# A change to a kernel

A Trainium2 kernel in raw Bass. Each change is traced through the code before it is run; then its result is given, and at the end why.

## The inputs

From the reference program:

~~~python
kernel_name = 'mk_gps_d1_gnn_r8_4fe827'
~~~

The reference program's inputs, by name, type and shape:

~~~text
x: float32 [6250, 512]
src: int32 [100000]
dst: int32 [100000]
L0_gnn_W1: float32 [512, 512]
L0_gnn_b1: float32 [512]
L0_gnn_W2: float32 [512, 512]
L0_gnn_b2: float32 [512]
L0_mix_w_qkv: float32 [512, 1536]
L0_mix_w_proj: float32 [512, 512]
L0_mix_b_proj: float32 [512]
L0_ffn_Wr_sp: float32 [512, 8]
L0_ffn_br_sp: float32 [8]
L0_ffn_Wr_fq: float32 [512, 8]
L0_ffn_br_fq: float32 [8]
L0_ffn_Ws1: float32 [512, 256]
L0_ffn_bs1: float32 [256]
L0_ffn_Ws2: float32 [256, 512]
L0_ffn_bs2: float32 [512]
L0_ffn_W1_sp: float32 [8, 512, 256]
L0_ffn_b1_sp: float32 [8, 256]
L0_ffn_W2_sp: float32 [8, 256, 512]
L0_ffn_b2_sp: float32 [8, 512]
L0_ffn_W1_fq: float32 [8, 512, 256]
L0_ffn_b1_fq: float32 [8, 256]
L0_ffn_W2_fq: float32 [8, 256, 512]
L0_ffn_b2_fq: float32 [8, 512]
~~~

## The kernel

This version passes the check below. Parts that the changes do not touch are left out, as marked.

~~~python
from contextlib import ExitStack
import concourse.bass as bass
from concourse import mybir
F32 = mybir.dt.float32
F16 = mybir.dt.float16
I32 = mybir.dt.int32
ALU = mybir.AluOpType
ACT = mybir.ActivationFunctionType
X = mybir.AxisListType.X
P = 128
N = 6250
D = 512
KC = D // P
TILES = -(-N // P)
ROWS = TILES * P
TAIL = N - (TILES - 1) * P
CHUNK = 7
CHUNKS = TILES // CHUNK
# ... lines 19 to 32 left out
PBANKS = 3
E = 8
BANKS = 2
EE = E * BANKS
TB = TILES * BANKS
# ... lines 38 to 48 stand in the diff
CREDIT_F = CHUNK
CREDIT_SH = 1
CONSTS = 13
PLAN_TOUCH = 4
PLAN_KNOWN = 19
# ... lines 54 to 56 left out
ROUTE_HOT = 8
WGIN = 4
WMIX = 9
AHEAD = 3
# ... lines 61 to 67 stand in the diff
    def done(self, instruction):
        instruction.then_inc(self.sem, 1)
        self.count += 1
    def wait(self):
        self.engine.wait_ge(self.sem, self.count)
    def then(self, instruction):
        self.done(instruction)
        self.wait()
# ... lines 76 to 78 left out
def gps_layer(nc, x, src, dst, w1, b1, w2, b2, w_qkv, w_proj, b_proj, wr_sp, br_sp, wr_fq, br_fq,
              ws1, bs1, ws2, bs2, w1_sp, b1_sp, w2_sp, b2_sp, w1_fq, b1_fq, w2_fq, b2_fq, out):
    with ExitStack() as ctx:
# ... lines 82 to 87 left out
        base_rows = nc.dram_tensor("base_rows", (ROWS, D), F32).ap()
# ... lines 89 to 91 left out
        slot_y = nc.dram_tensor("slot_y", (SLOT_TILES * P, D), F32).ap()
        AGG = TILES * D
        arena = sb("arena", [P, AGG + KC * 3 * D + KC * D], F32)
        work = sb("work", [P, 14848], F32)
        agg = arena[:, 0:AGG]
        def part(tensor, at, shape, dt=F32):
            n = 1
            for s in shape:
                n *= s
            words = n // 2 if dt == F16 else n
            assert at + words <= tensor.shape[1], (at, shape)
            ap = tensor[:, at:at + words]
            if dt != F32:
                ap = ap.bitcast(dt)
            if len(shape) == 2:
                ap = ap.rearrange("p (a b) -> p a b", a=shape[0])
            if len(shape) == 3:
                ap = ap.rearrange("p (a b c) -> p a b c", a=shape[0], b=shape[1])
            return ap
# ... lines 111 to 118 left out
        ones32 = sb("ones32", [P, P], F32)
# ... lines 120 to 203 left out
        gate = part(work, 8564, [TB])
        before = part(work, 3724, [TILES * EE])
# ... lines 206 to 208 left out
        n_tiles = part(work, 6860, [EE])
        tile_end = part(work, 6876, [EE])
# ... lines 211 to 214 left out
        expert_f = part(work, 7202, [SLOT_TILES])
        first_best = part(work, 7314, [E])
        tile_bound = part(work, 7322, [TILES])
        wide = part(work, 0, [SLOT_TILES, EE])
        slot_i = part(work, 8336, [TB], I32)
        weight_at = part(work, 8434, [P], I32)
        bias_at = part(work, 9456, [P], I32)
        gates = part(work, 8672, [TILES, EE])
        stage = [part(work, 512 * k, [D]) for k in range(CHUNK)]
        slot_now = part(work, 9584, [CHUNK * BANKS], I32)
        b1_all = part(work, 3584, [EE * FF])
        sx = [part(work, 512 * k, [D]) for k in range(UNROLL)]
        sx_t = [part(work, 2048 + 512 * k, [KC, P]) for k in range(2)]
# ... lines 228 to 239 stand in the diff
        pads_set, pads_written, ends_in = sem("pads_set"), sem("pads_written"), sem("ends_in")
        plan_own = sem("plan_own")
        touch_summed, at_summed = sem("touch_summed"), sem("at_summed")
        win_in, edge_turned, edge_ready = sem("win_in"), sem("edge_turned"), sem("edge_ready")
# ... lines 244 to 261 left out
        o_landed = [sem(f"o_landed{k}") for k in range(CHUNK)]
# ... lines 263 to 277 left out
        we_landed, b1_landed = sem("we_landed"), sem("b1_landed")
        sx_landed = [sem(f"sx_landed{k}") for k in range(UNROLL)]
        sx_turned, sx_t_ready, e_up, e_biased = sem("sx_turned"), sem("sx_t_ready"), sem("e_up"), sem("e_biased")
        e_act, e_turned, he_t_ready, e_down, e_out = (
            sem("e_act"), sem("e_turned"), sem("he_t_ready"), sem("e_down"), sem("e_out"))
        b2_landed, y_idx_ready, gates_ready = sem("b2_landed"), sem("y_idx_ready"), sem("gates_ready")
        g_turned, g_t_ready, g_done, f_own, f_ready = (
            sem("g_turned"), sem("g_t_ready"), sem("g_done"), sem("f_own"), sem("f_ready"))
        out_stored = [sem(f"out_stored{k}") for k in range(CHUNK)]
        pool_mark, act_mark, dve_mark, sp_mark = sem("pool_mark"), sem("act_mark"), sem("dve_mark"), sem("sp_mark")
        ye_stored = [base_stored, qkv_stored]
        YE_FROM = 16 * TILES
        SCATTER_FROM = 16 * TILES
        scattered = row_in[0:CHUNK]
# ... lines 292 to 298 stand in the diff
        def weight_tiles(w):
            return w.rearrange("(c p) n -> p c n", p=P)
        def spread(ap, n):
            return ap.unsqueeze(2).broadcast_to([ap.shape[0], ap.shape[1], n])
# ... lines 303 to 305 left out
        def _(sp):
            def hold(sem, value):
                if not isinstance(value, int) or value > 0:
                    sp.wait_ge(sem, value)
                    sp.sem_inc(sp_mark, 1)
            agg_tiles = agg.rearrange("p (t d) -> p t d", t=TILES)
            with sp.Fori(0, CHUNKS - 1) as c:
                sp.dma_start(agg_tiles[:, bass.ds(c * CHUNK, CHUNK), :],
# ... lines 314 to 316 left out
                sp.sem_inc(x_ready, 1)
# ... lines 318 to 323 left out
            sp.wait_ge(x_landed, 16 * (CHUNKS + 1))
            sp.sem_inc(x_ready, 1)
            sp.dma_start(wqkv_sb, weight_tiles(w_qkv)).then_inc(wqkv_landed, 16)
            sp.dma_start(wproj_sb, weight_tiles(w_proj)).then_inc(wqkv_landed, 16)
            with sp.Fori(0, CHUNKS) as c:
# ... lines 329 to 333 left out
                sp.sem_inc(pair_free, 1)
            sp.dma_start(slot_x[2 * TILES * P:, :].rearrange("(t p) d -> p t d", p=P),
                         repeat(zero32[:, :], SLOT_TILES - 2 * TILES)).then_inc(zeros_stored, 16)
            sp.wait_ge(seg_done, CREDIT_SEG)
            sp.dma_start(pair_in, xn_pair[0:P, :].rearrange("p (h d) -> p h d", h=2)).then_inc(pair_landed, 16)
            with sp.Fori(0, TILES) as i:
# ... lines 340 to 350 left out
                sp.sem_inc(qkv_free, 1)
# ... lines 352 to 365 left out
            with nc.allow_non_contiguous_dma(reason="bias columns, a few hundred words"):
# ... lines 367 to 375 left out
                for to, of in loads:
                    sp.dma_start(to, of).then_inc(wmix_landed, 16)
# ... lines 378 to 383 left out
            def mix_load(t, last=False):
                if not isinstance(t, int) or t > 0:
                    hold(q_turned, t)
                    sp.dma_start(q_in, qkv_rows[rows_of(t), 0:D]).then_inc(q_landed, 16)
# ... lines 388 to 390 left out
                else:
                    sp.dma_start(x_in, x[rows_of(t), :]).then_inc(xr_landed, 16)
# ... lines 393 to 400 left out
            def base_store(t):
                hold(base_ready, t + 2)
                sp.dma_start(base_rows[rows_of(t), :], agg_tile(t)).then_inc(base_stored, 16)
            def weights_load(b, e):
                wa, wb = ((w1_sp, w2_sp), (w1_fq, w2_fq))[b]
                at = e * EXPERT_W + b * (E * EXPERT_W)
                sp.dma_start(arena[:, bass.ds(at, KC * FF)].rearrange("p (c n) -> p c n", c=KC),
                             wa[bass.ds(e, 1)].rearrange("a (c p) n -> p (a c) n", p=P)).then_inc(we_landed, 16)
                sp.dma_start(arena[:, bass.ds(at + KC * FF, FC * D)].rearrange("p (c n) -> p c n", c=FC),
                             wb[bass.ds(e, 1)].rearrange("a (c p) n -> p (a c) n", p=P)).then_inc(we_landed, 16)
            over = EXPERT_W // D
            with sp.Fori(0, E) as e:
                for k in range(over):
                    base_store(e * over + k)
                hold(base_stored, e * (16 * over) + 16 * over)
                weights_load(0, e)
            with sp.Fori(E * over, TILES) as t:
                base_store(t)
            sp.wait_ge(base_stored, 16 * TILES)
            with sp.Fori(0, E) as e:
                weights_load(1, e)
            for k in range(CHUNK):
                sp.wait_ge(scattered[k], SCATTERED)
            def slot_load(j, k):
                sp.dma_start(sx[k], slot_x[rows_of(j), :]).then_inc(sx_landed[k], 16)
# ... lines 426 to 477 stand in the diff
            made = Steps(pool, consts)
            made.done(pool.memset(ident[:, :], 0.0))
            made.done(pool.memset(ones16[:, :], 1.0))
            made.wait()
            made.done(pool.affine_select(out=ident[:, :], in_=ident[:, :], compare_op=ALU.not_equal, fill=1.0,
                                         base=0, pattern=[[-1, P]], channel_multiplier=1))
            made.done(pool.affine_select(out=prefix16[:, :], in_=ones16[:, :], compare_op=ALU.is_ge, fill=0.0,
                                         base=0, pattern=[[1, P]], channel_multiplier=-1))
            made.done(pool.memset(ones32[:, :], 1.0))
            made.done(pool.iota(count[:, :], [[1, P]], base=0, channel_multiplier=0,
                                allow_small_or_imprecise_dtypes=True))
            made.done(pool.iota(pair_no[:, :], [[P, SETS]], base=0, channel_multiplier=1,
                                allow_small_or_imprecise_dtypes=True))
            made.done(pool.iota(node16[:, :], [[1, P]], base=0, channel_multiplier=0,
                                allow_small_or_imprecise_dtypes=True))
            made.done(pool.memset(eps[:, :], EPS))
            made.done(pool.memset(minus_half[:, :], -0.5))
            made.done(pool.memset(zero16[:, :], 0.0))
            made.done(pool.memset(zero32[:, :], 0.0))
            made.done(pool.memset(never, NEVER))
            assert made.count == CONSTS
# ... lines 499 to 504 stand in the diff
                for to, of in ((win_src, src_win), (win_dst, dst_win)):
                    pool.indirect_dma_start(out=to[:, j, :], out_offset=None, in_=of[:, :],
                                            in_offset=bass.IndirectOffsetOnAxis(ap=win_idx[:, j:j + 1], axis=0),
                                            bounds_check=last_window, oob_is_err=False).then_inc(win_in, 16)
            with pool.Fori(0, CHUNKS) as c:
                pool.wait_ge(hi_done, c + 1)
                pool.sem_inc(pool_mark, 1)
                pair = pairs_out[:, bass.ds((c % 2) * (CHUNK * 2 * D), CHUNK * 2 * D)] \
                    .rearrange("p (t h d) -> p t h d", t=CHUNK, h=2)
                pool.tensor_tensor(pair[:, :, 1, :],
                                   agg[:, bass.ds(c * (CHUNK * D), CHUNK * D)].rearrange("p (t d) -> p t d", t=CHUNK),
                                   pair[:, :, 0, :], ALU.subtract).then_inc(lo_done, 1)
            pool.wait_ge(edge_ready, 4)
            pool.wait_ge(pair_stored, 16 * CHUNKS)
            with pool.Fori(0, TILES) as i:
                for third in range(PER // PBANKS):
                    g0 = third * PBANKS
                    pool.wait_ge(seg_done, i * PER + (g0 + PBANKS))
                    pool.sem_inc(pool_mark, 1)
# ... lines 524 to 527 left out
                    pool.sem_inc(pool_mark, 1)
                    for s in range(2 * g0, 2 * (g0 + PBANKS)):
                        pool.indirect_dma_start(out=rows[:, s, :], out_offset=None, in_=xn_pair[:, :],
                                                in_offset=bass.IndirectOffsetOnAxis(ap=src_now[:, s:s + 1], axis=0),
                                                bounds_check=last_node, oob_is_err=False).then_inc(row_in[s], 16)
            pool.wait_ge(wmix_landed, 16 * WMIX)
            def x_and_bias(t):
                pool.wait_ge(xr_landed, t * 16 + 16)
                wait_from(pool, xa_done, t)
                pool.sem_inc(pool_mark, 1)
                pool.tensor_tensor(x_b, x_in, bproj_row, ALU.add).then_inc(xb_ready, 1)
                pool.wait_ge(var_ready, t + 1)
                pool.sem_inc(pool_mark, 1)
                pool.tensor_tensor(rs_all[:, bass.ds(t, 1)], var2, minus_half[:, :], ALU.pow).then_inc(rs_ready, 1)
            x_and_bias(0)
            with pool.Fori(1, TILES) as t:
                x_and_bias(t)
            pool.wait_ge(zeros_stored, 16 * (TILES + 1))
            with pool.Fori(0, CHUNKS) as c:
                for k in range(CHUNK):
                    pool.wait_ge(staged, c * (2 * CHUNK) + (2 * k + 2))
                    pool.sem_inc(pool_mark, 1)
                    for b in range(BANKS):
                        pool.indirect_dma_start(
                            out=slot_x[:, :],
# ... lines 553 to 570 stand in the diff
                return act.activation(to, of, ACT.Copy, **kw)
            def flat(w):
                return w.rearrange("a b -> (a b)")
            def sixteen(v):
                return v.rearrange("(a b) -> a b", a=16)
# ... lines 576 to 584 left out
            with act.Fori(0, CHUNKS) as c:
# ... lines 586 to 589 left out
                act.sem_inc(act_mark, 1)
# ... lines 591 to 595 left out
            for h in range(2):
                copy(edge_src[:, :, h], bank[4 + h][:, :]).then_inc(edge_ready, 1)
            with act.Fori(0, TILES) as i:
                act.wait_ge(xn_turned, i + 1)
                copy(xn_t.rearrange("p a b -> p (a b)"), bank[0][:, :]).then_inc(xn_t_ready, 1)
# ... lines 601 to 606 left out
                copy(qkv_out[:, 2, :], bank[3][:, :]).then_inc(v_ready, 1)
            act.wait_ge(seg_added, CREDIT_BANK + PAIRS)
            act.wait_ge(wgin_landed, 16 * WGIN)
            def hidden(t):
                wait_from(act, h_turned, t)
                act.sem_inc(act_mark, 1)
                copy(h_now, agg_tile(t)).then_inc(h_ready, 1)
# ... lines 614 to 619 left out
            def turned_hidden(t):
                act.wait_ge(h_turned, t + 1)
                wait_from(act, up_done, t)
                copy(h_t.rearrange("p a b -> p (a b)"), bank[0][:, :]).then_inc(h_t_ready, 1)
# ... lines 624 to 639 left out
            for hp in range(KC):
                copy(mix_w[:, hp, :], bank[4 + hp][:, :], scale=k_sum[:, hp:hp + 1]).then_inc(mixw_ready, 1)
            def turned_q(t):
                act.wait_ge(q_turned, t + 1)
                wait_from(act, att_done, t)
                copy(q_t.rearrange("p a b -> p (a b)"), bank[0][:, :]).then_inc(q_t_ready, 1)
            def turned_xm(t):
                act.wait_ge(xm_turned, t + 1)
                wait_from(act, lg_done, t)
                copy(xm_t.rearrange("p a b -> p (a b)"), bank[5][:, :]).then_inc(xm_t_ready, 1)
# ... lines 650 to 669 left out
            with act.Fori(0, CHUNKS) as c:
                for k in range(CHUNK):
# ... lines 672 to 675 left out
                    copy(xm_t.rearrange("p a b -> p (a b)"), bank[5][:, :]).then_inc(xm_t_ready, 1)
                shared_gelu(c * CHUNK + (CHUNK - 1))
            def turn_slot(j, k):
                act.wait_ge(sx_turned, j + 1)
                copy(sx_t[k % 2].rearrange("p a b -> p (a b)"), bank[k % 2][:, :]).then_inc(sx_t_ready, 1)
# ... lines 681 to 706 stand in the diff
                    copy(gates_t[k][0:EE + 1, :], bank[0][0:EE + 1, 0:P]).then_inc(g_t_ready, 1)
        @block.tensor
        def _(pe):
            def turn(to, tile, n=KC):
                for c in range(n):
                    last = pe.transpose(to[:, c * P:(c + 1) * P], tile[:, c * P:(c + 1) * P], ident[:, :])
                return last
            def product(to, stationary, moving):
                for c, (s, m) in enumerate(zip(stationary, moving)):
                    last = pe.matmul(to, s, m, start=c == 0, stop=c == len(stationary) - 1)
                return last
            pe.wait_ge(consts, CONSTS)
            pe.wait_ge(plan_own, PLAN_TOUCH)
            pe.matmul(bank[0][:, 0:2 * WSLOTS * TILES], ones32[0:WPARTS, :],
                      touch[0:WPARTS].rearrange("p a w n -> p (a w n)"), start=True, stop=True).then_inc(touch_summed, 1)
            pe.wait_ge(plan_own, PLAN_KNOWN)
            for j in range(SETS):
                last = pe.matmul(bank[1][0:1, j * P:(j + 1) * P], agg_off[:, j:j + 1], ident[:, :],
                                 start=True, stop=True)
            last.then_inc(at_summed, 1)
            pe.wait_ge(plan_own, PLAN_STEPS)
            for n, of in enumerate((local, off_tile)):
                for h in range(2):
                    for j in range(SETS):
                        last = pe.transpose(bank[2 + 2 * n + h][:, j * P:(j + 1) * P],
                                            of[:, j, h * P:(h + 1) * P], ident[:, :])
                    last.then_inc(edge_turned, 1)
            pe.wait_ge(wqkv_landed, 32)
            pe.wait_ge(edge_ready, 4)
            with pe.Fori(0, TILES) as i:
                def segment(u):
# ... lines 738 to 742 left out
                    for h in range(2):
                        for half in range(2):
                            last = pe.matmul(to, pick[:, u, h, :], rows[:, 2 * u + h, half * D:(half + 1) * D],
                                             start=h + half == 0, stop=h + half == 2)
                    last.then_inc(seg_done, 1)
# ... lines 748 to 752 left out
                for n, (free, done) in enumerate(((q_less, q_done), (k_ready, k_done), (v_ready, v_done))):
                    pe.wait_ge(free, i + 1)
                    product(bank[1 + n][:, :], [xn_t[:, c, :] for c in range(KC)],
                            [wqkv_sb[:, c, n * D:(n + 1) * D] for c in range(KC)]).then_inc(done, 1)
# ... lines 757 to 761 left out
            for c in range(KC):
                last = pe.matmul(bank[1][:, c * P:(c + 1) * P], ones32[:, :], top_diag[:, c, :], start=True, stop=True)
            last.then_inc(top_spread, 1)
# ... lines 765 to 767 left out
            def context(t, b):
                pe.wait_ge(k_expd, t + 1)
                for hp in range(KC):
# ... lines 771 to 773 left out
                    last = pe.matmul(bank[3][:, hp:hp + 1], ek, ones32[:, 0:1], start=False, stop=True,
                                     skip_group_check=True)
                last.then_inc(kv_used, 1)
# ... lines 777 to 780 left out
            def gin_up(t):
                pe.wait_ge(h_t_ready, t + 1)
                wait_from(pe, up_act, t * KC)
                for m in range(KC):
                    last = product(bank[1][:, m * P:(m + 1) * P], [w1_sb[:, c, m * P:(m + 1) * P] for c in range(KC)],
                                   [h_t[:, c, :] for c in range(KC)])
                last.then_inc(up_done, 1)
# ... lines 788 to 856 left out
            with pe.Fori(0, CHUNKS) as c:
                for k in range(CHUNK):
# ... lines 859 to 865 left out
                    pe.wait_ge(sh_act, t * FC + CREDIT_SH * FC)
                    for m in range(FC):
                        last = product(bank[6][:, m * P:(m + 1) * P],
                                       [ws1_sb[:, n, m * P:(m + 1) * P] for n in range(KC)],
# ... lines 870 to 879 stand in the diff
            def expert_up(j, k):
                at = weights(j)
                pe.wait_ge(sx_t_ready, j + 1)
                product(bank[2 + k % 2][:, 0:FF], [sx_t[k % 2][:, c, :] for c in range(KC)],
                        [arena[:, bass.ds(at + c * FF, FF)] for c in range(KC)]).then_inc(e_up, 1)
            def turn_hidden(j, k):
                pe.wait_ge(e_act, j + 1)
                turn(bank[4 + k % 2], he[k % 2], FC).then_inc(e_turned, 1)
            def expert_down(j, k):
                at = weights(j)
# ... lines 890 to 912 stand in the diff
            with pe.Fori(0, CHUNKS) as c:
                for k in range(CHUNK):
# ... lines 915 to 921 stand in the diff
        def _(dve):
            dve.memset(pad_src, 0).then_inc(pads_set, 1)
            dve.memset(pad_dst, NO_NODE).then_inc(pads_set, 1)
            dve.memset(agg[:, (TILES - 1) * D:], 0.0).then_inc(tail_zeroed, 1)
            dve.sem_inc(pair_free, CREDIT_PAIR)
            dve.sem_inc(seg_added, CREDIT_BANK)
            for s in (q_less, k_ready, v_ready, qkv_free, gin_done, gin_kept):
                dve.sem_inc(s, 1)
            for s, n in ((sh_up, 1), (sh_down, 1), (base_ready, 1), (sh_act, FC)):
                dve.sem_inc(s, n * CREDIT_SH)
            dve.sem_inc(f_ready, CREDIT_F)
            plan = Steps(dve, plan_own)
            dve.wait_ge(consts, CONSTS)
            plan.done(dve.tensor_scalar(bounds[:, 0, :], count[:, 0:TILES], float(P), None, ALU.mult))
            plan.then(dve.tensor_scalar(bounds[:, 1, :], count[:, 0:TILES], float(P), float(P), ALU.mult, ALU.add))
# ... lines 937 to 961 left out
            with dve.Fori(0, CHUNKS) as c:
                dve.wait_ge(x_ready, c + 1)
                dve.sem_inc(dve_mark, 1)
# ... lines 965 to 967 left out
                dve.sem_inc(dve_mark, 1)
# ... lines 969 to 973 left out
                for k in range(CHUNK):
                    dve.tensor_scalar(agg_tile(c * CHUNK + k), agg_tile(c * CHUNK + k), moments[:, k, 0:1],
                                      rstd[:, k:k + 1], ALU.subtract, ALU.mult).then_inc(xn_done, 1)
                dve.wait_ge(xn_done, c * CHUNK + CHUNK)
                dve.sem_inc(dve_mark, 1)
# ... lines 979 to 981 left out
            plan.wait()
# ... lines 983 to 992 left out
            dve.wait_ge(pair_stored, 16 * CHUNKS)
# ... lines 994 to 996 left out
            dve.sem_inc(seg_done, CREDIT_SEG)
            def unpair():
                dve.tensor_tensor(xn_tile, pair_in[:, 0, :], pair_in[:, 1, :], ALU.add).then_inc(xn_ready, 1)
# ... lines 1000 to 1003 left out
            def add(i, u):
# ... lines 1005 to 1008 left out
                dve.tensor_tensor(to, bank[4 + u % PBANKS][:, :], to, ALU.add).then_inc(seg_added, 1)
# ... lines 1010 to 1015 left out
            with dve.Fori(0, TILES) as i:
# ... lines 1017 to 1028 left out
                dve.tensor_reduce(head[:, 1, :], q3, X, ALU.add).then_inc(soft_own, 1)
# ... lines 1030 to 1032 left out
                dve.tensor_tensor(q3, q3, spread(head[:, 2, :], HD), ALU.mult).then_inc(q_ready, 1)
                dve.wait_ge(k_exp, i + 1)
                dve.scalar_tensor_tensor(out=qkv_out[:, 1, :], in0=bank[2][:, :], scalar=0.0, in1=qkv_out[:, 1, :],
                                         op0=ALU.max, op1=ALU.add).then_inc(k_ready, 1)
# ... lines 1037 to 1059 left out
            def keep_gin(t):
                dve.wait_ge(gin_done, t + 2)
                dve.tensor_tensor(agg_tile(t), bank[4][:, :], b2_row, ALU.add).then_inc(gin_kept, 1)
# ... lines 1063 to 1079 left out
            def residual(t):
                dve.wait_ge(att_done, t + 1)
                dve.wait_ge(xb_ready, t + 1)
                dve.tensor_tensor(xa, bank[3][:, :], x_b, ALU.add).then_inc(xa_done, 1)
# ... lines 1084 to 1087 left out
                dve.sem_inc(dve_mark, 1)
                dve.bn_stats(st6, agg_tile(t)).then_inc(ln_own, 1)
                dve.wait_ge(ln_own, t * 3 + 1)
                dve.sem_inc(dve_mark, 1)
                dve.bn_aggr(mv2, st6).then_inc(ln_own, 1)
                dve.wait_ge(ln_own, t * 3 + 2)
                dve.tensor_scalar(var2, mv2[:, 1:2], EPS, None, ALU.add).then_inc(var_ready, 1)
                dve.tensor_copy(mean_all[:, bass.ds(t, 1)], mv2[:, 0:1]).then_inc(ln_own, 1)
# ... lines 1096 to 1110 left out
            route = Steps(dve, route_own)
# ... lines 1112 to 1131 left out
            for h in range(2):
                cols = slice(h * half, (h + 1) * half)
                route.done(dve.tensor_copy(before[:, cols], bank[h][:, 0:half]))
                route.done(dve.tensor_copy(tile_n[:, cols], bank[2 + h][:, 0:half]))
            route.wait()
            dve.sem_inc(counts_read, 2)
            def of_expert(ap, be):
                return ap.rearrange("p (t e) -> p e t", e=EE)[:, be, :]
            for be in range(EE):
                route.done(dve.tensor_tensor_scan(of_expert(tile_inc, be), ones32[:, 0:TILES], of_expert(tile_n, be),
                                                  0.0, ALU.mult, ALU.add))
            route.wait()
            total = tile_inc[:, (TILES - 1) * EE:]
            route.then(dve.tensor_scalar(tile_bound, count[:, 0:TILES], float(P), None, ALU.mult))
# ... lines 1146 to 1152 stand in the diff
            route.then(dve.tensor_tensor(place, place, tile_n, ALU.subtract))
            route.then(dve.tensor_tensor(key, hot, by_expert(place), ALU.mult))
            route.then(dve.tensor_reduce(rank, key, X, ALU.add))
            route.then(dve.tensor_scalar(keep, rank, float(CAP), None, ALU.is_le))
            route.then(dve.tensor_tensor(gate, gate, keep, ALU.mult))
            route.then(dve.tensor_tensor(place.rearrange("p (t e) -> p t e", e=EE),
                                         place.rearrange("p (t e) -> p t e", e=EE), repeat(tile_row, TILES), ALU.add))
            route.then(dve.tensor_tensor(key, hot, by_expert(place), ALU.mult))
            route.then(dve.tensor_reduce(slot_f, key, X, ALU.add))
            route.then(dve.tensor_scalar(slot_i, slot_f, 1.0, None, ALU.subtract))
# ... lines 1163 to 1170 stand in the diff
                dve.wait_ge(scattered[k], c * 32 + SCATTER_FROM)
                dve.tensor_scalar(stage[k], agg_tile(t), mean_all[:, bass.ds(t, 1)], rs_all[:, bass.ds(t, 1)], ALU.subtract, ALU.mult
                                  ).then_inc(staged, 1)
                dve.tensor_copy(slot_now[:, 2 * k:2 * k + 2], slot_i[:, bass.ds(c * (CHUNK * BANKS) + k * BANKS, BANKS)]
                                ).then_inc(staged, 1)
            def keep_base(t):
                dve.wait_ge(sh_down, t + (CREDIT_SH + 1))
                dve.tensor_tensor(agg_tile(t), bank[7][:, :], agg_tile(t), ALU.add).then_inc(base_ready, 1)
            with dve.Fori(0, CHUNKS) as c:
# ... lines 1180 to 1184 left out
            dve.wait_ge(b1_landed, 16 * BANKS)
            def add_bias(j, k):
                at = dve.value_load(bias_at[0:1, bass.ds(j, 1)], min_val=0, max_val=(EE - 1) * FF)
                dve.wait_ge(e_up, j + 1)
                dve.tensor_tensor(he[k % 2], bank[2 + k % 2][:, 0:FF], b1_all[:, bass.ds(at, FF)], ALU.add
                                  ).then_inc(e_biased, 1)
            def turn_hidden(j, k):
                dve.wait_ge(e_turned, j + 1)
                dve.tensor_copy(he_t[k % 2].rearrange("p a b -> p (a b)"), bank[4 + k % 2][:, 0:FF]).then_inc(he_t_ready, 1)
            def result(j, k, stored):
# ... lines 1195 to 1229 stand in the diff
        "L0_ffn_Ws2", "L0_ffn_bs2", "L0_ffn_W1_sp", "L0_ffn_b1_sp", "L0_ffn_W2_sp", "L0_ffn_b2_sp", "L0_ffn_W1_fq",
        "L0_ffn_b1_fq", "L0_ffn_W2_fq", "L0_ffn_b2_fq"]
def kernel(**inputs):
    import numpy as _np
# ... lines 1234 to 1246 left out
~~~

## The check

Each version is built for the chip and then run in the instruction-level simulator with its race detector on. The run must end, and the outputs must be finite and agree with the reference within bounds. A version can fail by a data race, a semaphore race, a deadlock, NaN or inf, wrong values, a read of memory that it has not written, or a refusal by the build. The simulator fills memory that was never written with NaN and refuses most reads of bytes that still belong to an earlier tile.

## Change 1, to the kernel above

~~~diff
--- before.py
+++ after.py
@@ -38,11 +38,15 @@
 FF = 256
 FC = FF // P
 CAP = -(-5 * 32 * 1024 // (4 * E))
-SLOT_TILES = BANKS * (TILES + E - 1)
+BANK_TILES = TILES + E - 1
+SLOT_TILES = BANKS * BANK_TILES
 EXPERT_W = KC * FF + FC * D
 EPS = 1e-5
 NEVER = -1e30
 UNROLL = 4
+STEPS = CHUNK + 1
+LATE = 3
+TURNS = CHUNKS
 CREDIT_PAIR = 2
 CREDIT_SEG = PER
 CREDIT_BANK = PBANKS
@@ -61,7 +65,7 @@
 assert (TILES - 1) % AHEAD == 0 and EXPERT_W % D == 0
 assert TILES == CHUNK * CHUNKS and WROWS == WSLOTS * WPARTS
 assert WINDOWS + TILES - 1 <= PAIRS and PAIRS + PER <= SETS * P and PER % PBANKS == 0
-assert SLOT_TILES <= P and SLOT_TILES % UNROLL == 0
+assert SLOT_TILES <= P and BANK_TILES % UNROLL == 0 and BANK_TILES == TURNS * STEPS
 class Steps:
     def __init__(self, engine, sem):
         self.engine, self.sem, self.count = engine, sem, 0
@@ -228,12 +232,13 @@
         he = [part(work, 3072 + 256 * k, [FF]) for k in range(2)]
         he_t = [part(work, 11920 + 256 * k, [FC, P]) for k in range(2)]
         ye = [part(work, 10896 + 512 * k, [D]) for k in range(2)]
-        y_in = [[part(arena, 1536 * k + 512 * b, [D]) for b in range(BANKS)] for k in range(CHUNK)]
-        o_in = [part(arena, 1536 * k + 1024, [D]) for k in range(CHUNK)]
-        fin = 1536 * CHUNK
+        y_in = [part(arena, 2 * D * k, [D]) for k in range(CHUNK)]
+        o_in = [part(arena, 2 * D * k + D, [D]) for k in range(CHUNK)]
+        fin = 2 * D * CHUNK
         gates_t = [part(arena, fin + P * k, [P]) for k in range(CHUNK)]
         gates_now = [part(arena, fin + P * CHUNK + (EE + 1) * k, [EE + 1]) for k in range(CHUNK)]
         b2_all = part(arena, fin + (P + EE + 1) * CHUNK, [D])
+        assert fin + (P + EE + 1) * CHUNK + D <= E * EXPERT_W
         bank = [ctx.enter_context(nc.psum_tensor(f"bank{k}", [P, D], F32)) for k in range(8)]
         consts = sem("consts")
         edges_copied = sem("edges_copied")
@@ -292,7 +297,8 @@
         SCATTERED = SCATTER_FROM + 16 * CHUNKS * BANKS
         y_landed = [row_in[CHUNK:2 * CHUNK], scattered]
         Y_FROM = [16 * TILES, SCATTERED]
-        O_FROM = 0
+        O_FROM = [0, 16 * CHUNKS]
+        OUT_FROM = 16 * CHUNKS
         block = ctx.enter_context(nc.Block())
         def rows_of(t, n=1):
             return bass.ds(t * P, n * P)
@@ -426,52 +432,77 @@
             def slot_store(j, k):
                 hold(e_out, j + 1)
                 sp.dma_start(slot_y[rows_of(j), :], ye[k % 2]).then_inc(ye_stored[k % 2], 16)
+            def o_load(t, k):
+                sp.dma_start(o_in[k], base_rows[rows_of(t), :]).then_inc(o_landed[k], 16)
             for k in range(UNROLL):
                 slot_load(k, k)
-            with sp.Fori(0, SLOT_TILES // UNROLL - 1) as g:
+            with sp.Fori(0, BANK_TILES // UNROLL) as g:
                 for k in range(UNROLL):
                     j = g * UNROLL + k
                     hold(sx_turned, j + 1)
                     slot_load(j + UNROLL, k)
                     slot_store(j, k)
-            for k in range(UNROLL):
-                slot_store(SLOT_TILES - UNROLL + k, k)
-            sp.wait_ge(e_down, SLOT_TILES)
+            sp.wait_ge(e_down, BANK_TILES)
             for b, v in enumerate((b2_sp, b2_fq)):
                 sp.dma_start(b2_all[b * E:(b + 1) * E, :], v).then_inc(b2_landed, 16)
             sp.dma_start(b2_all[EE:EE + 1, :], bs2.unsqueeze(0)).then_inc(b2_landed, 16)
-            def o_load(t, k):
-                sp.dma_start(o_in[k], base_rows[rows_of(t), :]).then_inc(o_landed[k], 16)
+            for k in range(CHUNK - LATE + 1):
+                o_load(k, k)
+            def turn_of_bank1(h, first=False, last=False):
+                for k in range(STEPS):
+                    j = h * STEPS + (BANK_TILES + k)
+                    if not last or k < STEPS - UNROLL:
+                        hold(sx_turned, j + 1)
+                        slot_load(j + UNROLL, k % UNROLL)
+                    slot_store(j, k)
+                    if k:
+                        hold(f_ready, h * CHUNK + (k + CREDIT_F))
+                        sp.dma_start(base_rows[rows_of(h * CHUNK + (k - 1)), :], o_in[k - 1]
+                                     ).then_inc(out_stored[k - 1], 16)
+                    if k < LATE - 1:
+                        u = CHUNK - LATE + 1 + k
+                        if not first:
+                            hold(out_stored[u], h * 16)
+                        o_load(h * CHUNK + u, u)
+                    elif k >= LATE and not last:
+                        hold(out_stored[k - LATE], h * 16 + 16)
+                        o_load(h * CHUNK + (CHUNK + k - LATE), k - LATE)
+            turn_of_bank1(0, first=True)
+            with sp.Fori(1, TURNS - 1) as h:
+                turn_of_bank1(h)
+            turn_of_bank1(TURNS - 1, last=True)
             def o_store(t, k, last=False):
-                hold(f_ready, t + (1 + CREDIT_F))
+                hold(f_ready, t + (TILES + 1 + CREDIT_F))
                 if last:
                     sp.dma_start(out[(TILES - 1) * P:N, :], o_in[k][0:TAIL, :]).then_inc(out_stored[k], 16)
                 else:
                     sp.dma_start(out[rows_of(t), :], o_in[k]).then_inc(out_stored[k], 16)
-            LATE = 3
             for k in range(CHUNK):
+                sp.wait_ge(out_stored[k], OUT_FROM)
                 o_load(k, k)
             for k in range(CHUNK):
                 o_store(k, k)
                 if k >= LATE:
-                    sp.wait_ge(out_stored[k - LATE], 16)
+                    sp.wait_ge(out_stored[k - LATE], OUT_FROM + 16)
                     o_load(CHUNK + k - LATE, k - LATE)
             with sp.Fori(1, CHUNKS - 1) as c:
                 for k in range(CHUNK):
                     t = c * CHUNK + k
                     o_store(t, k)
                     kk = (k - LATE) % CHUNK
-                    hold(out_stored[kk], c * 16 + (16 if k >= LATE else 0))
+                    hold(out_stored[kk], c * 16 + (OUT_FROM + (16 if k >= LATE else 0)))
                     o_load(t + (CHUNK - LATE), kk)
             for k in range(CHUNK):
                 t = TILES - CHUNK + k
                 o_store(t, k, last=k == CHUNK - 1)
                 if k < LATE:
                     kk = k - LATE + CHUNK
-                    sp.wait_ge(out_stored[kk], 16 * (CHUNKS - 1))
+                    sp.wait_ge(out_stored[kk], OUT_FROM + 16 * (CHUNKS - 1))
                     o_load(t + CHUNK - LATE, kk)
             for k in range(CHUNK):
-                sp.wait_ge(out_stored[k], 16 * CHUNKS)
+                sp.wait_ge(out_stored[k], OUT_FROM + 16 * CHUNKS)
+            for s in ye_stored:
+                sp.wait_ge(s, YE_FROM + 8 * SLOT_TILES)
             sp.wait_ge(zeros_stored, 16 * (TILES + 1))
         @block.gpsimd
         def _(pool):
@@ -499,6 +530,7 @@
             last_node = pool.to_reg(N - 1)
             last_window = pool.to_reg(WROWS - 1)
             last_slot = pool.to_reg(SLOT_TILES * P - 1)
+            pool_last = [pool.to_reg(BANK_TILES * P - 1), last_slot]
             pool.wait_ge(ends_in, 16)
             pool.wait_ge(plan_own, PLAN_KNOWN)
             for j in range(SETS):
@@ -553,18 +585,20 @@
                             out_offset=bass.IndirectOffsetOnAxis(ap=slot_now[:, 2 * k + b:2 * k + b + 1], axis=0),
                             in_=stage[k], in_offset=None, bounds_check=last_slot, oob_is_err=False
                         ).then_inc(scattered[k], 16)
-            for s in ye_stored:
-                pool.wait_ge(s, YE_FROM + 16 * SLOT_TILES // 2)
-            with pool.Fori(0, CHUNKS) as c:
-                for k in range(CHUNK):
-                    pool.wait_ge(y_idx_ready, c * CHUNK + (k + 1))
-                    pool.wait_ge(f_ready, c * CHUNK + (k + 1))
-                    pool.sem_inc(pool_mark, 1)
-                    for b in range(BANKS):
-                        pool.indirect_dma_start(
-                            out=y_in[k][b], out_offset=None, in_=slot_y[:, :],
-                            in_offset=bass.IndirectOffsetOnAxis(ap=slot_now[:, 2 * k + b:2 * k + b + 1], axis=0),
-                            bounds_check=last_slot, oob_is_err=False).then_inc(y_landed[b][k], 16)
+            for b in range(BANKS):
+                rows_made = (b + 1) * BANK_TILES * P
+                for s in ye_stored:
+                    pool.wait_ge(s, YE_FROM + 8 * BANK_TILES * (b + 1))
+                with pool.Fori(0, CHUNKS) as c:
+                    for k in range(CHUNK):
+                        n = c * CHUNK + (b * TILES + k + 1)
+                        pool.wait_ge(y_idx_ready, n)
+                        pool.wait_ge(f_ready, n)
+                        pool.sem_inc(pool_mark, 1)
+                        pool.indirect_dma_start(out=y_in[k], out_offset=None, in_=slot_y[0:rows_made, :],
+                                                in_offset=bass.IndirectOffsetOnAxis(ap=slot_now[:, k:k + 1], axis=0),
+                                                bounds_check=pool_last[b], oob_is_err=False
+                                                ).then_inc(y_landed[b][k], 16)
         @block.scalar
         def _(act):
             def copy(to, of, **kw):
@@ -681,26 +715,31 @@
             def expert_gelu(j, k):
                 act.wait_ge(e_biased, j + 1)
                 act.activation(he[k % 2], he[k % 2], ACT.Gelu).then_inc(e_act, 1)
-            turn_slot(0, 0)
-            expert_gelu(0, 0)
-            with act.Fori(0, SLOT_TILES // UNROLL - 1) as g:
+            with act.Fori(0, BANK_TILES // UNROLL) as g:
                 for k in range(UNROLL):
-                    turn_slot(g * UNROLL + (k + 1), k + 1)
-                    expert_gelu(g * UNROLL + (k + 1), k + 1)
-            for k in range(UNROLL - 1):
-                turn_slot(SLOT_TILES - UNROLL + k + 1, k + 1)
-                expert_gelu(SLOT_TILES - UNROLL + k + 1, k + 1)
-            act.wait_ge(e_down, SLOT_TILES)
+                    turn_slot(g * UNROLL + k, k)
+                    expert_gelu(g * UNROLL + k, k)
             for k in range(CHUNK):
                 act.wait_ge(scattered[k], SCATTERED)
+            with act.Fori(0, TURNS) as h:
+                for k in range(STEPS):
+                    turn_slot(h * STEPS + (BANK_TILES + k), k)
+                    expert_gelu(h * STEPS + (BANK_TILES + k), k)
+                    if k < CHUNK:
+                        act.wait_ge(y_landed[0][k], h * 16 + Y_FROM[0])
+                        act.sem_inc(act_mark, 1)
+                        copy(slot_now[:, k:k + 1], slot_i[:, bass.ds(h * (CHUNK * BANKS) + k * BANKS, 1)]
+                             ).then_inc(y_idx_ready, 1)
+            for k in range(CHUNK):
+                act.wait_ge(y_landed[0][k], Y_FROM[0] + 16 * CHUNKS)
                 copy(gates_now[k][:, EE:EE + 1], ones32[:, 0:1]).then_inc(ones_set, 1)
+            act.wait_ge(sx_turned, SLOT_TILES)
             with act.Fori(0, CHUNKS) as c:
                 for k in range(CHUNK):
-                    for b in range(BANKS):
-                        act.wait_ge(y_landed[b][k], c * 16 + Y_FROM[b])
+                    act.wait_ge(y_landed[1][k], c * 16 + Y_FROM[1])
                     act.sem_inc(act_mark, 1)
-                    copy(slot_now[:, 2 * k:2 * k + 2],
-                         slot_i[:, bass.ds(c * (CHUNK * BANKS) + k * BANKS, BANKS)]).then_inc(y_idx_ready, 1)
+                    copy(slot_now[:, k:k + 1], slot_i[:, bass.ds(c * (CHUNK * BANKS) + (k * BANKS + 1), 1)]
+                         ).then_inc(y_idx_ready, 1)
                     copy(gates_now[k][:, 0:EE], gates.rearrange("p t e -> p (t e)")[:, bass.ds(c * (CHUNK * EE) + k * EE, EE)]
                          ).then_inc(gates_ready, 1)
                     act.wait_ge(g_turned, c * CHUNK + (k + 1))
@@ -870,10 +909,10 @@
                                        [xm_t[:, n, :] for n in range(KC)])
                     last.then_inc(sh_up, 1)
                 shared_down(c * CHUNK + (CHUNK - 1))
-            pe.wait_ge(we_landed, 16 * 2 * EE)
+            pe.wait_ge(we_landed, 16 * 2 * E)
             pe.wait_ge(routed, 1)
-            def turn_slot(j, k, g):
-                pe.wait_ge(sx_landed[k % UNROLL], g * 16 + 16)
+            def turn_slot(j, k, landed):
+                pe.wait_ge(sx_landed[k % UNROLL], landed)
                 turn(bank[k % 2], sx[k % UNROLL]).then_inc(sx_turned, 1)
             def weights(j):
                 return pe.value_load(weight_at[0:1, bass.ds(j, 1)], min_val=0, max_val=(EE - 1) * EXPERT_W)
@@ -890,23 +929,25 @@
                 pe.wait_ge(he_t_ready, j + 1)
                 product(bank[6 + k % 2][:, :], [he_t[k % 2][:, m, :] for m in range(FC)],
                         [arena[:, bass.ds(at + (KC * FF + m * D), D)] for m in range(FC)]).then_inc(e_down, 1)
-            turn_slot(0, 0, 0)
+            def filled(j, k, landed):
+                turn_slot(j, k, landed)
+                turn_hidden(j - 1, k + 1)
+                expert_up(j, k)
+                expert_down(j - 1, k + 1)
+            turn_slot(0, 0, 16)
             expert_up(0, 0)
-            with pe.Fori(0, SLOT_TILES // UNROLL - 1) as g:
+            for k in range(1, UNROLL):
+                filled(k, k, 16)
+            with pe.Fori(1, BANK_TILES // UNROLL) as g:
                 for k in range(UNROLL):
-                    j = g * UNROLL + k
-                    turn_slot(j + 1, k + 1, g + (k + 1) // UNROLL)
-                    turn_hidden(j, k)
-                    expert_up(j + 1, k + 1)
-                    expert_down(j, k)
-            for k in range(UNROLL):
-                j = SLOT_TILES - UNROLL + k
-                if k < UNROLL - 1:
-                    turn_slot(j + 1, k + 1, SLOT_TILES // UNROLL - 1)
-                turn_hidden(j, k)
-                if k < UNROLL - 1:
-                    expert_up(j + 1, k + 1)
-                expert_down(j, k)
+                    filled(g * UNROLL + k, k, g * 16 + 16)
+            pe.wait_ge(we_landed, 16 * 2 * EE)
+            with pe.Fori(0, TURNS) as h:
+                for k in range(STEPS):
+                    filled(h * STEPS + (BANK_TILES + k), k,
+                           h * (16 * STEPS // UNROLL) + 16 * (BANK_TILES // UNROLL + k // UNROLL + 1))
+            turn_hidden(SLOT_TILES - 1, 1)
+            expert_down(SLOT_TILES - 1, 1)
             pe.wait_ge(b2_landed, 48)
             pe.wait_ge(ones_set, CHUNK)
             pe.wait_ge(e_out, SLOT_TILES)
@@ -915,7 +956,7 @@
                     pe.wait_ge(gates_ready, c * CHUNK + (k + 1))
                     pe.matmul(bank[0][0:EE + 1, 0:P], gates_now[k], ident[:, :], start=True, stop=True).then_inc(g_turned, 1)
                     pe.wait_ge(g_t_ready, c * CHUNK + (k + 1))
-                    pe.wait_ge(f_ready, c * CHUNK + (k + 1))
+                    pe.wait_ge(f_ready, c * CHUNK + (TILES + k + 1))
                     pe.matmul(bank[1 + k][:, :], gates_t[k][0:EE + 1, :], b2_all[0:EE + 1, :],
                               start=True, stop=True).then_inc(g_done, 1)
         @block.vector
@@ -1146,7 +1187,11 @@
             fits = place.rearrange("p (e t) -> p e t", e=EE)
             route.then(dve.tensor_tensor(fits, spread(total, TILES), repeat(tile_bound, EE), ALU.is_gt))
             route.then(dve.tensor_reduce(n_tiles, fits, X, ALU.add))
-            route.then(dve.tensor_tensor_scan(tile_end, ones32[:, 0:EE], n_tiles, 0.0, ALU.mult, ALU.add))
+            for b in range(BANKS):
+                of = slice(b * E, (b + 1) * E)
+                route.done(dve.tensor_tensor_scan(tile_end[:, of], ones32[:, 0:E], n_tiles[:, of], float(b * BANK_TILES),
+                                                  ALU.mult, ALU.add))
+            route.wait()
             route.then(dve.tensor_tensor(tile_row, tile_end, n_tiles, ALU.subtract))
             route.then(dve.tensor_scalar(tile_row, tile_row, float(P), None, ALU.mult))
             route.then(dve.tensor_tensor(place, before, tile_inc, ALU.add))
@@ -1163,8 +1208,12 @@
             route.then(dve.tensor_tensor(by_expert(gates.rearrange("p t e -> p (t e)")), hot, spread(gate, E), ALU.mult))
             route.then(dve.tensor_tensor(wide, repeat(tile_end, SLOT_TILES), spread(count[:, 0:SLOT_TILES], EE), ALU.is_le))
             route.then(dve.tensor_reduce(expert_f, wide, X, ALU.add))
-            route.then(dve.tensor_scalar(weight_at[:, 0:SLOT_TILES], expert_f, float(EE - 1), float(EXPERT_W), ALU.min, ALU.mult))
-            route.then(dve.tensor_scalar(bias_at[:, 0:SLOT_TILES], expert_f, float(EE - 1), float(FF), ALU.min, ALU.mult))
+            for b in range(BANKS):
+                of = slice(b * BANK_TILES, (b + 1) * BANK_TILES)
+                last = float((b + 1) * E - 1)
+                route.done(dve.tensor_scalar(weight_at[:, of], expert_f[:, of], last, float(EXPERT_W), ALU.min, ALU.mult))
+                route.done(dve.tensor_scalar(bias_at[:, of], expert_f[:, of], last, float(FF), ALU.min, ALU.mult))
+            route.wait()
             dve.sem_inc(routed, 1)
             def stage_xm(c, k):
                 t = c * CHUNK + k
@@ -1195,35 +1244,40 @@
                 dve.wait_ge(e_down, j + 1)
                 dve.wait_ge(ye_stored[k % 2], stored)
                 dve.tensor_copy(ye[k % 2], bank[6 + k % 2][:, :]).then_inc(e_out, 1)
+            def filled(j, k, stored):
+                turn_hidden(j - 1, k + 1)
+                add_bias(j, k)
+                result(j - 1, k + 1, stored)
             for k in range(CHUNK):
                 dve.wait_ge(scattered[k], SCATTERED)
             add_bias(0, 0)
-            per = UNROLL // 2
-            with dve.Fori(0, SLOT_TILES // UNROLL - 1) as g:
+            for k in range(1, UNROLL):
+                filled(k, k, YE_FROM + 16 * ((k - 1) // 2))
+            with dve.Fori(1, BANK_TILES // UNROLL) as g:
                 for k in range(UNROLL):
-                    j = g * UNROLL + k
-                    turn_hidden(j, k)
-                    add_bias(j + 1, k + 1)
-                    result(j, k, g * (16 * per) + (YE_FROM + 16 * (k // 2)))
-            for k in range(UNROLL):
-                j = SLOT_TILES - UNROLL + k
-                turn_hidden(j, k)
-                if k < UNROLL - 1:
-                    add_bias(j + 1, k + 1)
-                result(j, k, YE_FROM + 16 * (j // 2))
+                    filled(g * UNROLL + k, k, g * (8 * UNROLL) + (YE_FROM + 16 * ((k - 1) // 2)))
+            with dve.Fori(0, TURNS) as h:
+                for k in range(STEPS):
+                    filled(h * STEPS + (BANK_TILES + k), k,
+                           h * (8 * STEPS) + (YE_FROM + 8 * BANK_TILES + 16 * ((k - 1) // 2)))
+                    if k:
+                        u = k - 1
+                        dve.wait_ge(o_landed[u], h * 16 + (O_FROM[0] + 16))
+                        dve.wait_ge(y_landed[0][u], h * 16 + (Y_FROM[0] + 16))
+                        dve.scalar_tensor_tensor(out=o_in[u], in0=y_in[u],
+                                                 scalar=gate[:, bass.ds(h * (CHUNK * BANKS) + u * BANKS, 1)],
+                                                 in1=o_in[u], op0=ALU.mult, op1=ALU.add).then_inc(f_ready, 1)
+            turn_hidden(SLOT_TILES - 1, 1)
+            result(SLOT_TILES - 1, 1, YE_FROM + 16 * (SLOT_TILES // 2 - 1))
             with dve.Fori(0, CHUNKS) as c:
                 for k in range(CHUNK):
                     t = c * CHUNK + k
                     dve.wait_ge(g_done, t + 1)
-                    dve.wait_ge(o_landed[k], c * 16 + (O_FROM + 16))
+                    dve.wait_ge(o_landed[k], c * 16 + (O_FROM[1] + 16))
                     dve.tensor_tensor(o_in[k], bank[1 + k][:, :], o_in[k], ALU.add).then_inc(f_own, 1)
-                    dve.wait_ge(y_landed[0][k], c * 16 + (Y_FROM[0] + 16))
-                    dve.wait_ge(f_own, t * 2 + 1)
-                    dve.scalar_tensor_tensor(out=o_in[k], in0=y_in[k][0], scalar=gate[:, bass.ds(t * BANKS, 1)],
-                                             in1=o_in[k], op0=ALU.mult, op1=ALU.add).then_inc(f_own, 1)
                     dve.wait_ge(y_landed[1][k], c * 16 + (Y_FROM[1] + 16))
-                    dve.wait_ge(f_own, t * 2 + 2)
-                    dve.scalar_tensor_tensor(out=o_in[k], in0=y_in[k][1], scalar=gate[:, bass.ds(t * BANKS + 1, 1)],
+                    dve.wait_ge(f_own, t + 1)
+                    dve.scalar_tensor_tensor(out=o_in[k], in0=y_in[k], scalar=gate[:, bass.ds(t * BANKS + 1, 1)],
                                              in1=o_in[k], op0=ALU.mult, op1=ALU.add).then_inc(f_ready, 1)
 _INS = ["x", "src", "dst", "L0_gnn_W1", "L0_gnn_b1", "L0_gnn_W2", "L0_gnn_b2", "L0_mix_w_qkv", "L0_mix_w_proj",
         "L0_mix_b_proj", "L0_ffn_Wr_sp", "L0_ffn_br_sp", "L0_ffn_Wr_fq", "L0_ffn_br_fq", "L0_ffn_Ws1", "L0_ffn_bs1",
~~~

### Trace

1. Hunks in order.
 - Constants: BANK_TILES = 49+7 = 56, SLOT_TILES = 112, STEPS = 8, TURNS = 7.
 - `y_in`/`o_in`: one pair of 512-word pieces per k, with `fin` = 7168.
 - `O_FROM` is now [0, 112], and OUT_FROM = 112.
 - SP: bank 0 slots, then `turn_of_bank1`, which also loads and stores `base_rows` through `o_in`; later waits shift by OUT_FROM.
 - Pool: gathers one bank at a time from `slot_y[0:rows_made]`.
 - ACT: index copies move into bank 1's turns.
 - PE: `we_landed` is waited twice, at 16\*2\*E and at 16\*2\*EE; `filled` loops; `f_ready` shifted by TILES.
 - DVE: slot numbering per bank, clamps per bank, `filled` loops, bank 0 combined during bank 1.

2. Space. `b2_all` starts at 7168+145\*7 = 8183 and ends at 8695, below E\*EXPERT_W = 16384. All new pieces lie inside bank 0's weights, so they may be written only once bank 0's products are over. SP has `sp.wait_ge(e_down, BANK_TILES)` before `b2_all` and the first `o_load`. Pool waits for `ye_stored` at 784+448, which covers stores 0 to 55, each behind `e_out` and hence `e_down`. Both orders hold.

3. Could bank 1 still read arena words below 16384? The scan for b=1 starts at 56.0, and bank 0's ends are at most 56 because 49 tiles split over 8 experts round up to at most 56. For j≥56, all eight bank 0 ends are ≤ j, so `expert_f` is 8 to 16, clamped to 15, and weights start at 16384 or above. For j<56 the count is at most 8, clamped to 7. The two ranges are disjoint.

4. Slot rotation.
 - Bank 0's SP loop loads up to j+4 = 59. Bank 1's turns load 60 to 111, and the last turn stops at k<4.
 - PE's landed value in bank 1 is 32h + 16(14 + k//4 + 1). For h=0,k=0 (j=56) that is 240, the fifteenth load of sx[0]. For h=6,k=7 it is 192+256 = 448 = 16\*28. Both match.
 - Parities agree because 56, 8 and 4 are even.

5. DVE `stored`: result(0) and result(1) wait for 784, result(2) for 800. At g=1,k=0, result(3) gets 32+784-16 = 800: one earlier store of that parity. At h=0,k=0, result(55) gets 784+448-16, or 27 stores. result(111) gets 55 stores. Each matches the number of earlier stores on its semaphore, and each reuse waits for the previous store.

6. Does bank 1 lock up? Store 55 needs result(55), in DVE's `filled(56)`; slot 56 was loaded at j=52, so it arrives.
 - At h=0,k=1, DVE needs o_landed[0]=16 and y_landed[0][0]=800. The index copy follows gelu(56), and the gather needs store 55 and f_ready≥1, which holds from credit 7. f_ready becomes 8, which is SP's hold of 0+1+7.
 - `o_in[5]` and `o_in[6]` load at SP's k=0 and k=1, before DVE's k=6 and k=7.
 - In a middle turn h=3, gather k waits for f_ready 21+k+1, which is tile 14+k consumed; SP reloads slots 0 to 4 after out_stored 64 and slots 5, 6 after 48 in that turn.
 - The last turn loads nothing for a next one, so every o_landed reaches 112 and every out_stored 112. No cycle appears.

7. Final phase. f_ready starts at 56. PE and Pool wait for t+50, meaning tile t-7 is finished; SP's store waits for t+57. `f_own` grows by one per tile and DVE waits for t+1. `slot_now` columns are rewritten only after the gather counted by `y_landed`. These counts close.

8. Two DMA uses of DRAM: bank 0's gather names rows 0 to 7167 while SP stores rows from 7168 up. `base_rows` tile t is read, combined, then stored, and reread after out_stored reaches 112. In PSUM, PE's `expert_down(j-1)` needs `he_t_ready`, which DVE gives after result(j-2), so banks 6 and 7 are free.

9. Now `pe.wait_ge(we_landed, 16 * 2 * E)`, value 256. Formerly the value was 512, the total of all 32 loads. SP issues bank 0's 16 loads within `weights_load(0, e)`, each `.then_inc(we_landed, 16)`, then waits `sp.wait_ge(base_stored, 16 * TILES)`, then issues bank 1's 16 loads on the same semaphore. Does anything make bank 0's loads land first?

10. Up to this wait `base_stored` counts stores to `base_rows`, not the weight loads. No printed SP line waits for `we_landed`, and no bank 1 load depends on PE having passed the 256 wait: `base_stored` needs only the shared-expert work that precedes it. So up to 32 loads may be outstanding on one semaphore while the waited value counts 16 of them. The Trainium skill's DMA page (DMA: Bandwidth & Descriptors) says that completion is not FIFO per issuing engine, and warns that when two DMAs in flight share a semaphore, the later one's early increments can fill the count. Thus 256 can be met with, say, 250 increments of bank 0 and 6 of bank 1, leaving bank 0 weights unlanded when `expert_up(0, 0)` reads the arena.

11. Does timing hide it? Bank 0's last load follows store 31, and 17 more stores pass before bank 1's first load, so in a usual run bank 0 has landed well before and values would be right. That is no ordering, though: none of those stores waits for a weight load. `routed` carries nothing from SP's loads either. Among the other printed multi-load waits, `wqkv_landed` 32 and `b2_landed` 48 ask for the total, and `sx_landed`, `o_landed` and `out_stored` have a semaphore per slot. This wait is the odd one.

12. Operands: DVE `scalar_tensor_tensor` takes `y_in` and `o_in`, both SBUF from partition 0, with a [P,1] gate column; ACT copies one int column. These are legal. Slots -1 for empty rows, if any, depend on lines left out and are not used here.

13. Weighing: addresses, counts and progress all close. The one unordered point is the 256 wait on `we_landed`, met by increments of either bank's loads. Expected numbers would be right in the usual schedule, so a detector of semaphore races would speak first. The forecast is a semaphore race; the remaining doubt is whether the detector treats one queue's loads as ordered.

Verdict before the run: it fails with a semaphore race (chance of passing: 34 in 100).

### Result

The version passed the check.

## Why change 1 passed

A near version deadlocked:

~~~text
DeadlockException: Deadlock detected!
simulate(): machine quiescent with 6 timeline(s) still parked — deadlock:
  Core 0: DVE waits for SP, SP waits for DVE.
  The program has branches, so an instruction said to be still to come may never run.
  Core 0: DVE is stuck at I-5098 (RegisterAlu, just before kernel.py:1238): o_landed0 (Sem172) is 0 and must be >= 16. SP I-562 (DMACopy, kernel.py:448) would add 16, but comes 29 instructions after I-494, where SP is stuck; 2 more instructions would add to it.
[cut]
~~~

From that version to this one (the hunks that bear on the fault; 8 others are left out):

~~~diff
--- before.py
+++ after.py
@@ -431,7 +433,9 @@
                 hold(e_out, j + 1)
                 sp.dma_start(slot_y[rows_of(j), :], ye[k % 2]).then_inc(ye_stored[k % 2], 16)
+            def o_load(t, k):
+                sp.dma_start(o_in[k], base_rows[rows_of(t), :]).then_inc(o_landed[k], 16)
             for k in range(UNROLL):
                 slot_load(k, k)
-            with sp.Fori(0, SLOT_TILES // UNROLL - 1) as g:
+            with sp.Fori(0, BANK_TILES // UNROLL) as g:
                 for k in range(UNROLL):
                     j = g * UNROLL + k
@@ -439,25 +443,46 @@
                     slot_load(j + UNROLL, k)
                     slot_store(j, k)
-            for k in range(UNROLL):
-                slot_store(SLOT_TILES - UNROLL + k, k)
-            sp.wait_ge(e_down, SLOT_TILES)
+            sp.wait_ge(e_down, BANK_TILES)
             for b, v in enumerate((b2_sp, b2_fq)):
                 sp.dma_start(b2_all[b * E:(b + 1) * E, :], v).then_inc(b2_landed, 16)
             sp.dma_start(b2_all[EE:EE + 1, :], bs2.unsqueeze(0)).then_inc(b2_landed, 16)
-            def o_load(t, k):
-                sp.dma_start(o_in[k], base_rows[rows_of(t), :]).then_inc(o_landed[k], 16)
+            for k in range(CHUNK - LATE + 1):
+                o_load(k, k)
+            def turn_of_bank1(h, first=False, last=False):
+                for k in range(STEPS):
+                    j = h * STEPS + (BANK_TILES + k)
+                    if not last or k < STEPS - UNROLL:
+                        hold(sx_turned, j + 1)
+                        slot_load(j + UNROLL, k % UNROLL)
+                    slot_store(j, k)
+                    if k:
+                        hold(f_ready, h * CHUNK + (k + CREDIT_F))
+                        sp.dma_start(base_rows[rows_of(h * CHUNK + (k - 1)), :], o_in[k - 1]
+                                     ).then_inc(out_stored[k - 1], 16)
+                    if k < LATE - 1:
+                        u = CHUNK - LATE + 1 + k
+                        if not first:
+                            hold(out_stored[u], h * 16)
+                        o_load(h * CHUNK + u, u)
+                    elif k >= LATE and not last:
+                        hold(out_stored[k - LATE], h * 16 + 16)
+                        o_load(h * CHUNK + (CHUNK + k - LATE), k - LATE)
+            turn_of_bank1(0, first=True)
+            with sp.Fori(1, TURNS - 1) as h:
+                turn_of_bank1(h)
+            turn_of_bank1(TURNS - 1, last=True)
             def o_store(t, k, last=False):
-                hold(f_ready, t + (1 + CREDIT_F))
+                hold(f_ready, t + (TILES + 1 + CREDIT_F))
                 if last:
                     sp.dma_start(out[(TILES - 1) * P:N, :], o_in[k][0:TAIL, :]).then_inc(out_stored[k], 16)
                 else:
                     sp.dma_start(out[rows_of(t), :], o_in[k]).then_inc(out_stored[k], 16)
-            LATE = 3
             for k in range(CHUNK):
+                sp.wait_ge(out_stored[k], OUT_FROM)
                 o_load(k, k)
             for k in range(CHUNK):
                 o_store(k, k)
                 if k >= LATE:
-                    sp.wait_ge(out_stored[k - LATE], 16)
+                    sp.wait_ge(out_stored[k - LATE], OUT_FROM + 16)
                     o_load(CHUNK + k - LATE, k - LATE)
             with sp.Fori(1, CHUNKS - 1) as c:
~~~

The place most easily broken is bank 1's turn. DVE there waits `dve.wait_ge(o_landed[u], h * 16 + (O_FROM[0] + 16))` between expert results, while SP's slot stores wait for those results.

The near version had no `o_load` until every slot was stored. At h=0, k=1, DVE has finished result(56), so `e_out` is 57, and it needs `o_landed0` at 16. SP likely parks in `hold(e_out, j + 1)` for j=57, needing 58; the message does not name I-494's wait. The `o_landed0` load is 29 instructions later, hence "DVE waits for SP, SP waits for DVE".

The passing version issues `o_load(k, k)` for k = 0 to 4 after `sp.wait_ge(e_down, BANK_TILES)` and before bank 1. Tiles 5 and 6 load at SP steps 0 and 1, before DVE's steps 6 and 7. Later reloads run inside `turn_of_bank1`.

The early `we_landed` wait is ordered too. Stores 32 to 48 follow bank 0's last weight load on SP, and all these transfers span 128 partitions, so 16 engines each. The DMA page says an engine's increment lands only after its earlier writes. `sp.wait_ge(base_stored, 16 * TILES)` therefore proves bank 0's loads landed before bank 1's start.

On a chip. No chip run of this version is shown, and a pass in the simulator leaves that open.

The trace in hindsight. Steps 10, 11 and 13 went wrong. Step 11 said of the stores that "none of those stores waits for a weight load" and took this for no ordering.

Step 10 used the page's warning about shared semaphores but not the same page's rule that the increment is a strongly ordered write, behind every earlier write of that engine. EXPERT_W is 2048, so `over` is 4 and 17 stores follow load e=7. Store and load both have 128 as slowest dimension, so the full 784 covers all 16 engines. With that, 256 cannot be met by a mixture such as 250 and 6, because bank 1's loads are not yet issued while any bank 0 load is outstanding.

The printed `sp.wait_ge(base_stored, 16 * TILES)`, quoted in step 9, showed this before the run. How the checker models it is not shown. Step 6 correctly closed the deadlock the near version met; the other counts hold on recount.

To carry over. When a wait is lowered to part of a shared DMA semaphore's total, check whether a full wait on later DMAs of the same queue, over the same 16 engines, stands before the next loads. When a consumer moves into an earlier loop, check that its loads are issued before the producer queue waits on that consumer.
